# A change to a kernel

A Trainium2 kernel in raw Bass. Each change is traced through the code before it is run; then its result is given, and at the end why.

## The inputs

From the reference program:

~~~python
kernel_name = 'mk_flamingo_gated_d1_seqx_r2_70ffd4'
~~~

The reference program's inputs, by name, type and shape:

~~~text
x: float32 [2, 2048, 512]
ctx_1024: float32 [2, 128, 512]
g_xattn: float32 [1]
g_ffn: float32 [1]
L0_xattn_Wq: float32 [512, 512]
L0_xattn_Wk: float32 [512, 512]
L0_xattn_Wv: float32 [512, 512]
L0_xattn_Wo: float32 [512, 512]
L0_xattn_bq: float32 [512]
L0_xattn_bk: float32 [512]
L0_xattn_bv: float32 [512]
L0_xattn_bo: float32 [512]
L0_ffn_k0: bool [1024, 2048]
L0_ffn_k1: bool [2048, 2048]
L0_ffn_k2: bool [2048, 512]
L0_ffn_s0: float32 []
L0_ffn_s1: float32 []
L0_ffn_s2: float32 []
~~~

## The kernel

This version passes the check below. Parts that the changes do not touch are left out, as marked.

~~~python
from contextlib import ExitStack
import concourse.bass as bass
from concourse import mybir
P = 128
def gated_block_kernel(nc: bass.Bass, x, ctx, g_xattn, g_ffn, Wq, Wk, Wv, Wo, bq, bk, bv, bo,
                       k0, k1, k2, s0, s1, s2, out):
    f32, f16, f8 = mybir.dt.float32, mybir.dt.float16, mybir.dt.float8e5
    u8, u32 = mybir.dt.uint8, mybir.dt.uint32
    ALU = mybir.AluOpType
    ACT = mybir.ActivationFunctionType
    AX = mybir.AxisListType
    TOKENS, D = x.shape
    KEYS_ALL = ctx.shape[0]
    BATCHES = KEYS_ALL // P
    F = k1.shape[0]
    HEAD = 32
    HEADS = D // HEAD
    KT = D // P
    FT = F // P
    G = HEADS // 4
    CHUNK = 256
    TT = CHUNK // P
    CHUNKS = TOKENS // CHUNK
    PER_BATCH = CHUNKS // BATCHES
    U = G * TT
    VW = 2 * HEAD + 2
# ... lines 27 to 35 left out
    SCALE = HEAD ** -0.5
    PAIRS = FT // 2
    GROUPS = PAIRS // 2
    HALF = CHUNK // 2
    QW = 2 * P
# ... lines 41 to 46 left out
    P1, P2, P6, P5, P7, P4, P3 = range(7)
    PLAIN = [(0, (0, 1)), (0, (2, 3)), (0, (4, 5)), (0, (6, 7)), (1, (0, 1, 2)), (1, (3, 4, 5)), (1, (6, 7))]
    PLAIN_ENDS = (3, 6)
    SLOTS = [("L0", i, 0) for i in range(PAIRS)] + [("L2P", GROUPS - 1, h) for h in range(2)]
    for q in range(GROUPS):
        SLOTS += [("L1", q, s) for s in (P1, P2, P6, P5, P7)]
        SLOTS += [("L2", q - 1, h) for h in range(2)] if q else []
        SLOTS += [("L1", q, s) for s in (P4, P3)]
# ... lines 55 to 65 stand in the diff
        weave(15 + 2 * u, "PV", u)
    for t in range(TT):
        weave(28 + 2 * t, "CT", t)
        weave(31 + 2 * t, "WO", t)
        weave(32 + 2 * t, "N2", t)
        weave(33 + 2 * t, "T2", t)
    weave(31, "LOAD", 0)
    for t in range(TT):
# ... lines 74 to 109 stand in the diff
                  "T1": (2, 3), "CT": (2, 3), "WO": (0, 1), "T2": (6, 7)}
    FIRST_BANK = {item: KIND_BANKS[item[0]][item[1] % 2] for item in FIRST_ITEMS if item[0] in KIND_BANKS}
    def user_before(items, bank, item):
        before = [i for i in items[:items.index(item)] if bank.get(i) == bank[item]]
        return before[-1] if before else None
    es = ExitStack()
    with es:
        def sb(name, shape, dt):
            return es.enter_context(nc.sbuf_tensor(name, shape, dt))
        def sem(name):
            return es.enter_context(nc.semaphore(name))
        def pair_of(name):
            return [sem(name + "0"), sem(name + "1")]
        W0 = sb("W0", [P, KT, F], f8)
        W1 = sb("W1", [P, GROUPS, 7, PAIRS, QW], f8)
# ... lines 125 to 128 left out
        V = sb("V", [P, BATCHES, HEADS, VW], f16)
# ... lines 130 to 132 left out
        bq_c, bk_c = sb("bq_c", [P, KT], f32), sb("bk_c", [P, KT], f32)
        bo_b = sb("bo_b", [P, D], f32)
        Y = sb("Y", [P, TT, D], f32)
        X = sb("X", [P, TT, D], f32)
        R = sb("R", [P, TT, D], f32)
        xn = sb("xn", [P, 2, D], f32)
# ... lines 139 to 146 left out
        PT = sb("PT", [P, 2, 8, P], f16)
        pvs = sb("pvs", [P, 2, 4, 2 * HEAD], f32)
        attn = sb("attn", [P, TT, D], f32)
        H0 = sb("H0", [P, 2, PAIRS, 7, HALF], f16)
        Fp = sb("Fp", [P, 3, 8, HALF], f32)
# ... lines 152 to 159 stand in the diff
        halves = sb("halves", [P, 2, TT], f32)
        own_head = sb("own_head", [P, 4], f32)
        nmax = sb("nmax", [P, 2, 4], f32)
# ... lines 163 to 170 stand in the diff
        ctx_f = R[:, :, :]
        ctxT = hT[:, :, :].rearrange("p k n -> p (k n)").bitcast(f32).rearrange("p (k n) -> p k n", k=KT)
        Qst_f = Qst[:, :, :, :].rearrange("p a j n -> p (a j n)").bitcast(f32)
        Kf = [Qst_f[:, n * P:(n + 1) * P] for n in range(BATCHES * KT)]
        F_flat = Fp[:, :, :, :].rearrange("p a b n -> p (a b n)")
        KHL = F_flat[:, 0:KT * BATCHES * P].bitcast(f16).rearrange("p (a k n) -> p a k n", a=2, k=KT)
        Vf = Phl[:, 1].rearrange("p a n -> p (a n)").bitcast(f32)
        Kb = h1[:, :, :, :, :].rearrange("p a b n q -> p (a b n q)").rearrange("p (a k n) -> p a k n", a=2, k=KT)
        bv_b = Phl[:, 0].rearrange("p a n -> p (a n)").bitcast(f32)
        banks = [es.enter_context(nc.psum_tensor(f"bank{n}", [P, 512], f32)) for n in range(8)]
        q_dram = nc.dram_tensor("q_bounce", (G, 2, HEAD, 4, CHUNK), f16, kind="Internal").ap()
        k_dram = nc.dram_tensor("k_bounce", (2, HEAD, KT, 4, BATCHES * P), f16, kind="Internal").ap()
        scalars_in, bq_in, bk_in, bv_in, bo_in, ctx_in, wk_in, wv_in, wq_in, wo_in = (sem(n) for n in (
            "scalars_in", "bq_in", "bk_in", "bv_in", "bo_in", "ctx_in", "wk_in", "wv_in", "wq_in", "wo_in"))
        k0_in, k2_in = sem("k0_in"), sem("k2_in")
        k1_in = [sem(f"k1_in{q}") for q in range(GROUPS)]
        ident_made, ident_zero, v_ones, half_made, masks_made = (
# ... lines 188 to 194 stand in the diff
        wq_hi, wq_lo, wo_hi, wo_lo = sem("wq_hi"), sem("wq_lo"), sem("wo_hi"), sem("wo_lo")
        w0_step, w0_made, w2_made = sem("w0_step"), sem("w0_made"), sem("w2_made")
        w1_signs, w1_made = sem("w1_signs"), [sem(f"w1_made{q}") for q in range(GROUPS)]
        x_loaded, r_copied, out_stored = sem("x_loaded"), sem("r_copied"), sem("out_stored")
        ln_step, ln_mv, ln_var, ln_rstd, n1_ready = (sem(n) for n in (
            "ln_step", "ln_mv", "ln_var", "ln_rstd", "n1_ready"))
        wo_step, wo_mv, wo_var, wo_rstd, n2_ready = (sem(n) for n in (
# ... lines 202 to 223 left out
        tanh_x, tanh_f, _, fin_part, sgn0, _, h_scale, _, _, fin, wo_scale, abs0, abs1 = (
# ... lines 225 to 229 left out
        x_v = x.rearrange("(c p t) d -> c p (t d)", p=P, t=TT)
        out_v = out.rearrange("(c p t) d -> c p (t d)", p=P, t=TT)
        Y_flat, X_flat, R_flat = (b[:, :, :].rearrange("p t d -> p (t d)") for b in (Y, X, R))
        def by_rows(w):
            return w.rearrange("(k p) n -> p k n", p=P)
# ... lines 235 to 237 left out
        def load_k1(engine, q):
            for a in range(2):
                engine.dma_start(
                    W1[:, q, 2 * a:2 * a + 2].rearrange("p b i n -> p (b i) n").bitcast(u32),
                    k1_rows[q, a]).then_inc(k1_in[q], 16)
        @block.sync
# ... lines 244 to 266 stand in the diff
            for a in range(2):
                sp.dma_start(k_dram[a].rearrange("d m j n -> j d m n"), KHL[:, a, :, :]).then_inc(k_kept, 16)
            sp.wait_ge(k_kept, 32)
# ... lines 270 to 272 left out
            def attend(item, a):
# ... lines 274 to 309 left out
                if kind == "LOAD":
                    sp.wait_ge(xb_ready, nth(a, NT, NT - 1))
                    sp.dma_start(Y_flat, x_v[a + 1]).then_inc(x_loaded, 16)
            def keep_x1(a):
                sp.wait_ge(x1_ready, nth(a, NT, NT - 1))
                sp.dma_start(R_flat, X_flat).then_inc(r_copied, 16)
# ... lines 316 to 329 stand in the diff
                        sp.wait_ge(out_stored, nth(f - 1, 16, 15))
                        keep_x1(f)
            store(CHUNKS - 2)
            sp.wait_ge(out_stored, nth(CHUNKS - 2, 16, 15))
            keep_x1(CHUNKS - 1)
            for t in range(TT):
                sp.wait_ge(out_ready, nth(CHUNKS - 1, NT, t))
# ... lines 337 to 340 left out
        def _(pool):
# ... lines 342 to 345 left out
            pool.memset(halves[:, 0, :], -0.5).then_inc(half_made, 1)
            pool.memset(halves[:, 1, :], EPS).then_inc(half_made, 1)
            pool.memset(ones_mask[:, :], 0xbcbcbcbc).then_inc(masks_made, 1)
            pool.memset(eleventh_mask[:, :], 0x90909090).then_inc(masks_made, 1)
# ... lines 350 to 367 stand in the diff
                            own_head[:, :].rearrange("p (j o) -> p j o", o=1).to_broadcast([P, 4, P]),
                            ALU.mult).then_inc(k_masked, 1)
            def add_bias(a, t):
                pool.tensor_tensor(X[:, t, :], Y[:, t, :], bo_b[:, :], ALU.add).then_inc(xb_ready, 1)
            def attend(item, a):
                kind, n = item
                if item == ("LN", TT - 1):
                    pool.wait_ge(ln_mv, a + 1)
                    pool.tensor_tensor(var_eps[:, :], mv[:, :, 1], halves[:, 1, :], ALU.add).then_inc(ln_var, 1)
                    pool.wait_ge(ln_var, a + 1)
                    pool.tensor_tensor(rstd[:, :], var_eps[:, :], halves[:, 0, :], ALU.pow).then_inc(ln_rstd, 1)
# ... lines 379 to 387 stand in the diff
                        pool.wait_ge(x_loaded, 16)
                    add_bias(0, n)
                if kind == "CT" and a:
                    if n == 0:
                        pool.wait_ge(r_copied, nth(a - 1, 16, 15))
                        pool.wait_ge(n2_ready, nth(a - 1, NT, NT - 1))
                        pool.wait_ge(x_loaded, nth(a, 16, 15))
                    add_bias(a, n)
                if kind == "PV" and a:
                    g, t = divmod(n, TT)
                    pool.wait_ge(pv_scaled, nth(a, NU, n))
                    heads = attn[:, t, g * P:(g + 1) * P].rearrange("p (j d) -> p j d", j=4)
                    pool.tensor_tensor(heads, pvs[:, n % 2, :, 0:HEAD], pvs[:, n % 2, :, HEAD:2 * HEAD],
                                       ALU.add).then_inc(attn_ready, 1)
# ... lines 402 to 410 left out
        def _(act):
            def load(to, source, semaphore):
                act.dma_start(to, source).then_inc(semaphore, 16)
            with nc.allow_non_contiguous_dma(reason="two biases of 2 KiB, one feature per row"):
                load(bk_c[:, :], bk.rearrange("(k p) -> p k", p=P), bk_in)
                load(bq_c[:, :], bq.rearrange("(k p) -> p k", p=P), bq_in)
            for n, s in enumerate((g_xattn, g_ffn, s0, s1, s2)):
                load(scal[:, n:n + 1], to_all(s, 1), scalars_in)
            load(bo_b[:, :], to_all(bo, D), bo_in)
# ... lines 420 to 438 stand in the diff
                    act.wait_ge(scalars_in, 5 * 16)
                    nc.scalar.activation(c[:, 0:2], scal[:, 0:2], ACT.Tanh).then_inc(const_tanh, 1)
            def exponents(n, a, bank):
# ... lines 442 to 444 left out
                for j in range(4):
                    last = nc.scalar.activation(
# ... lines 447 to 449 left out
            def query_parts(n, a, bank):
                act.wait_ge(q_done, nth(a, NG, n))
                if a == 0 and n == 0:
                    act.wait_ge(bq_in, 16)
                if a >= 2 and n < 2:
                    act.wait_ge(q_kept[n % 2], nth_sent(a - 1, NG, n + 2, 32))
                if a >= 1 and n >= 2:
                    act.wait_ge(q_kept[n % 2], nth_sent(a, NG, n - 2, 32))
                if a == 1 and n < 2:
                    act.wait_ge(s_done, nth(0, NU, TT * (n + 2) + TT - 1))
                if a == 0 and n >= 2:
                    act.wait_ge(s_done, nth(0, NU, TT * (n - 2) + TT - 1))
                nc.scalar.activation(Qhl[:, n % 2, 0, :], bank[:, 0:CHUNK], ACT.Identity,
                                     bias=bq_c[:, n:n + 1], scale=1 / (XS * WS))
                if a or n:
                    act.wait_ge(q_lo, nth(a, NG, n - 1))
                nc.scalar.activation(Qf[:, :], bank[:, 0:CHUNK], ACT.Identity, bias=bq_c[:, n:n + 1],
                                     scale=1 / (XS * WS)).then_inc(q_split, 1)
            def attend_first(item):
                kind, n = item
                bank = banks[FIRST_BANK[item]] if item in FIRST_BANK else None
                if kind in CUT:
                    act.wait_ge(first_turned, CUT[kind] + n + 1)
                    if kind == "CT":
                        act.wait_ge(q_done, NG)
                    if kind == "T2":
                        act.wait_ge(const_step, 3)
# ... lines 477 to 484 stand in the diff
                    act.wait_ge(p_turned, n + 1)
                    if n >= 2:
                        act.wait_ge(pv_done, n - 1)
                    nc.scalar.activation(PT[:, n % 2, 0:4, :], bank.rearrange("p (j n) -> p j n", j=4),
                                         ACT.Copy, scale=PS).then_inc(p_hi, 1)
            def attend(item, a):
                kind, n = item
                bank = banks[LOOP_BANK[item]] if kind in ON_PE else None
                if kind in CUT:
                    k = CUT[kind] + n
                    if kind == "CT":
                        act.wait_ge(attn_ready, nth(a, NU, (G - 1) * TT + n))
                        source, scale = attn[:, n, :], 1.0
                    elif kind == "T1":
                        act.wait_ge(n1_ready, nth(a, NT, n))
                        source, scale = xn[:, n % 2, :], XS
                    else:
                        act.wait_ge(n2_ready, nth(a, NT, n))
                        source, scale = xn[:, n % 2, :], h_scale
                    if k >= 2:
                        act.wait_ge(crossed[k % 2], nth_sent(a, NX, k - 2))
                    elif a >= 2:
                        act.wait_ge(crossed[k % 2], nth_sent(a - 1, NX, k + NX - 2))
                    nc.scalar.activation(xs[:, k % 2, 0, :], source, ACT.Copy, scale=scale).then_inc(xs_hi, 1)
                if kind == "Q":
                    query_parts(n, a, bank)
                if kind == "S":
                    exponents(n, a, bank)
                if kind == "PS":
                    act.wait_ge(p_ready, nth(a, NU, n))
                    if a == 1 and n < 2:
                        act.wait_ge(v_lo, BATCHES)
                    if n >= 2:
                        act.wait_ge(p_crossed[n % 2], nth_sent(a, NU, n - 2))
                    elif a >= 2:
                        act.wait_ge(p_crossed[n % 2], nth_sent(a - 1, NU, n + NU - 2))
                    nc.scalar.activation(Phl[:, n % 2, 0, :], Pf[:, n % 2, :], ACT.Copy, scale=PS)\
                        .then_inc(p_hi, 1)
# ... lines 523 to 593 left out
            for a, item in FIRST:
# ... lines 595 to 597 left out
                else:
                    attend(item, a)
# ... lines 600 to 605 stand in the diff
        @block.vector
        def _(dve):
            V_ = nc.vector
            def follow_scalars():
# ... lines 610 to 612 left out
                V_.tensor_scalar(c[:, 4:6], c[:, 2:4], 2.0, -1.0, ALU.mult, ALU.add).then_inc(const_step, 1)
# ... lines 614 to 624 left out
            def words(w):
                return w.bitcast(u32)
# ... lines 627 to 640 left out
            def attend_first(item):
# ... lines 642 to 655 left out
                if kind == "PV":
# ... lines 657 to 662 left out
                    V_.tensor_tensor(
                        pvs[:, n % 2, :, :], v[:, :, 0:2 * HEAD],
                        rden[:, n % 2, :].rearrange("p (j o) -> p j o", o=1).to_broadcast([P, 4, 2 * HEAD]),
                        ALU.mult).then_inc(pv_scaled, 1)
# ... lines 667 to 674 stand in the diff
                    if n == 0:
                        dve.wait_ge(x_loaded, nth(a, 16, 15))
                    V_.bn_stats(stats[:, n, :], Y[:, n, :]).then_inc(ln_step, 1)
                    if n == TT - 1:
                        wait_apart(dve, ln_step, nth(a, NT, TT - 1))
                        for t in range(TT):
                            last = V_.bn_aggr(mv[:, t, :], stats[:, t, :])
# ... lines 682 to 687 left out
                if kind in CUT and not first:
# ... lines 689 to 692 left out
                            .then_inc(xs_lo, 1)
                    else:
# ... lines 695 to 701 stand in the diff
                if kind == "S":
                    dve.wait_ge(s_done, nth(a, NU, n))
                    V_.tensor_reduce(nmax[:, n % 2, :], bank[:, :].rearrange("p (j k) -> p j k", j=4),
                                     AX.X, ALU.max, negate=True).then_inc(s_max, 1)
# ... lines 706 to 710 left out
                if kind == "PV" and not first:
# ... lines 712 to 716 left out
                    V_.tensor_tensor(
                        pvs[:, n % 2, :, :], v[:, :, 0:2 * HEAD],
                        rden[:, n % 2, :].rearrange("p (j o) -> p j o", o=1).to_broadcast([P, 4, 2 * HEAD]),
                        ALU.mult).then_inc(pv_scaled, 1)
                if kind == "WO":
                    dve.wait_ge(wo_done, nth(a, NT, n))
                    dve.wait_ge(xb_ready, nth(a, NT, n))
                    V_.scalar_tensor_tensor(out=X[:, n, :], in0=bank[:, :], scalar=wo_scale,
                                            in1=X[:, n, :], op0=ALU.mult, op1=ALU.add)\
                        .then_inc(x1_ready, 1)
# ... lines 727 to 736 stand in the diff
                rows, of = (slice(0, 4), slice(0, 4)) if f == 0 else (slice(0, 7), slice(1, 8))
                V_.tensor_tensor(H0[:, 1, i, rows, :], Fp[:, i % 3, of, :], H0[:, 0, i, rows, :], ALU.subtract)\
                    .then_inc(l0_lo, 1)
            def add(q, s, f, to, bank):
                dve.wait_ge(l1_done, nth(f, NL1, 7 * q + s))
                V_.tensor_tensor(to[:, :, :], banks[bank][:, 0:CHUNK].rearrange("p (j n) -> p j n", j=2),
                                 to[:, :, :], ALU.add).then_inc(l1_sum, 1)
# ... lines 744 to 801 left out
            def prepare(item):
                kind, n = item
                if kind == "CX":
                    dve.wait_ge(ctx_turned, n + 1)
# ... lines 806 to 833 stand in the diff
                        .then_inc(wo_lo, 1)
                if kind == "SCALARS":
                    follow_scalars()
                    follow_sign()
# ... lines 838 to 844 stand in the diff
                                            op1=ALU.bitwise_xor).then_inc(w0_step, 1)
                    dve.wait_ge(w0_step, 2 * n + 2)
                    V_.scalar_tensor_tensor(out=a, in0=b, scalar=7, in1=a, op0=ALU.logical_shift_left,
                                            op1=ALU.bitwise_or).then_inc(w0_made, 1)
            def weight_step(q, step):
                Wg, made = W1[:, q], w1_made[q]
                L11, L12, L21, L22 = (Wg[:, b] for b in range(4))
                if step == 0:
                    dve.wait_ge(k1_in[q], 32)
                    blocks = words(Wg[:, 0:4].rearrange("p b i n -> p (b i n)"))
                    V_.tensor_scalar(blocks, blocks, 7, w1_mask[:, :], ALU.logical_shift_left,
                                     ALU.bitwise_xor).then_inc(w1_signs, 1)
# ... lines 857 to 875 left out
            V_.memset(own_head[:, :], 0.0).then_inc(head_zero, 1)
            dve.wait_ge(head_zero, 1)
            for j in range(4):
                V_.memset(own_head[j * HEAD:(j + 1) * HEAD, j:j + 1], 1.0).then_inc(head_made, 1)
            for a, item in FIRST:
# ... lines 881 to 893 stand in the diff
                    if f < CHUNKS - 1:
                        for ahead, item in woven(s, f):
                            attend(item, f + ahead)
            finish(CHUNKS - 1)
        @block.tensor
        def _(pe):
# ... lines 900 to 907 left out
            def turn_four(bank, of, semaphore):
                for k in range(4):
                    last = turn(bank[:, k * P:(k + 1) * P], of(k), ident[:, :])
                last.then_inc(semaphore, 1)
            def begin(item):
# ... lines 913 to 933 left out
                if kind == "V":
                    if n == 0:
                        pe.wait_ge(wv_in, 16)
                    for k in range(KT):
                        last = mm(bank[:, :], ctxT[:, k, n * P:(n + 1) * P], Wv_f[:, k, :],
# ... lines 939 to 952 left out
                if kind == "Q":
                    if n == 0:
                        pe.wait_ge(wq_lo, KT)
                        pe.wait_ge(first_lo, CUT["T1"] + TT)
                    queries(n, bank)
# ... lines 958 to 964 stand in the diff
                    last.then_inc(s_done, 1)
                if kind == "PV":
# ... lines 967 to 975 left out
            def queries(n, bank):
                for k in range(KT):
# ... lines 978 to 980 left out
                    last = mm(bank[:, 0:CHUNK], w_l, xT[:, k, :], start=False, stop=k == KT - 1)
                last.then_inc(q_done, 1)
            def weighted(n, bank, batch):
                g, t = divmod(n, TT)
                for j in range(4):
                    o, v = bank[:, j * P:j * P + VW - 1], V[:, batch, 4 * g + j, 0:VW - 1]
                    mm(o, PT[:, n % 2, j, :], v, start=True, stop=False)
                    last = mm(o, PT[:, n % 2, 4 + j, :], v, start=False, stop=True)
# ... lines 989 to 996 left out
            def attend(item, a):
                kind, n = item
                if kind not in ON_PE:
                    return
                batch = a // PER_BATCH
                before, since = user_before(LOOP_ITEMS, LOOP_BANK, item), a
                if before is None and a >= 2:
                    before, since = [i for i in LOOP_ITEMS if LOOP_BANK.get(i) == LOOP_BANK[item]][-1], a - 1
                if before is not None:
                    pe.wait_ge(*released(before, since))
                bank = banks[LOOP_BANK[item]]
                if kind == "Q":
                    if n == 0:
                        pe.wait_ge(crossed[0], nth_sent(a, NX, 0))
                        pe.wait_ge(crossed[1], nth_sent(a, NX, 1))
                    queries(n, bank)
                if kind == "S":
                    g, t = divmod(n, TT)
                    if n == 0 and a == 1:
                        pe.wait_ge(k_stacked, 64)
                    if t == 0:
                        pe.wait_ge(q_stacked[g % 2], nth_sent(a, NG, g, 32))
                    for j in range(4):
                        last = mm(bank[:, j * P:(j + 1) * P], Qst[:, g % 2, j, t * P:(t + 1) * P],
                                  Kst[:, 4 * g + j, batch, :], start=True, stop=True)
                    last.then_inc(s_done, 1)
                if kind == "PV":
                    pe.wait_ge(p_crossed[n % 2], nth_sent(a, NU, n))
                    weighted(n, bank, batch)
                if kind == "WO":
                    pe.wait_ge(crossed[n % 2], nth_sent(a, NX, TT + n))
                    projected(n, bank)
            def plain_product(q, s):
                half, pairs = PLAIN[s]
# ... lines 1031 to 1036 left out
                for i in pairs:
                    if q == 0:
                        pe.wait_ge(l0_lo, i + 1)
                    for j in range(2):
                        o = banks[half][:, j * CHUNK:(j + 1) * CHUNK]
                        for b in range(2):
# ... lines 1043 to 1045 left out
                            last = mm(o, w, H0[:, 1, i, 2 * b:2 * b + 2, :], start=False,
                                      stop=i == PAIRS - 1 and b == 1, skip_group_check=True)
                last.then_inc(l1_done, 1)
# ... lines 1049 to 1056 stand in the diff
                            pe.wait_ge(crossed[t % 2], nth_sent(f, NX, 2 * TT + t))
                    if n >= 3:
# ... lines 1059 to 1065 left out
                    for half in range(2):
                        o = banks[n % 3][:, half * CHUNK:(half + 1) * CHUNK]
                        for k in range(KT):
# ... lines 1069 to 1071 left out
                            last = mm(o, w, hT[:, KT + k, :], start=False, stop=k == KT - 1)
# ... lines 1073 to 1076 left out
                if kind == "L1":
# ... lines 1078 to 1096 left out
                    for i in range(PAIRS):
                        if s == P1 and n == 0:
                            pe.wait_ge(l0_lo, nth(f, NP, i))
                        for j in range(2):
                            o = banks[bank][:, j * HALF:(j + 1) * HALF]
                            w = W1[:, n, a_of, i, j * P:(j + 1) * P]
                            first = opens and i == 0 and j == 0
                            mm(o, w, H0[:, 0, i, b_of, :], start=first, stop=False, skip_group_check=True)
                            last = mm(o, w, H0[:, 1, i, b_of, :], start=False, stop=i == PAIRS - 1,
                                      skip_group_check=True)
                    last.then_inc(l1_done, 1)
            def second_feed(q, h, f, once=False):
# ... lines 1109 to 1115 left out
                for t in range(TT):
                    for jj in range(2):
# ... lines 1118 to 1120 left out
                        last = mm(banks[3 + t][:, :], lo, w2, start=False,
                                  stop=q == GROUPS - 1 and h == 1 and jj == 1)
                    if q == GROUPS - 1 and h == 1:
                        last.then_inc(l2_last, 1)
                if not (q == GROUPS - 1 and h == 1):
# ... lines 1126 to 1132 stand in the diff
                for s, slot in enumerate(SLOTS):
                    kind, q, h = slot
                    feed(slot, f)
# ... lines 1136 to 1147 left out
def kernel(**inputs):
# ... lines 1149 to 1154 left out
    for name in _INS:
# ... lines 1156 to 1163 left out
        args.append(nc.dram_tensor(f"in_{name}_dram", a.shape, _mybir.dt.from_np(a.dtype),
# ... lines 1165 to 1171 left out
~~~

## The check

Each version is built for the chip and then run in the instruction-level simulator with its race detector on. The run must end, and the outputs must be finite and agree with the reference within bounds. A version can fail by a data race, a semaphore race, a deadlock, NaN or inf, wrong values, a read of memory that it has not written, or a refusal by the build. The simulator fills memory that was never written with NaN and refuses most reads of bytes that still belong to an earlier tile.

## Change 1, to the kernel above

~~~diff
--- before.py
+++ after.py
@@ -55,11 +55,6 @@
     WEAVE = {}
     def weave(slot, kind, n, ahead=1):
         WEAVE.setdefault(slot, []).append((ahead, (kind, n)))
-    for g, slot in enumerate((1, 3, 5, 7)):
-        weave(slot, "Q", g)
-        weave(slot, "QS", g)
-    for g, slot in enumerate((3, 5, 13, 17)):
-        weave(slot, "QL", g)
     for u in range(U):
         weave(10 + 2 * u, "S", u)
         weave(11 + 2 * u, "PS", u)
@@ -74,36 +69,42 @@
         weave(36 + t, "LN", t, 2)
         weave(38 + t, "N1", t, 2)
         weave(39 + t, "T1", t, 2)
-    LOOP_ITEMS = [item for slot in sorted(WEAVE) for _, item in WEAVE[slot]]
-    LATER = 3
-    WEAVE_0 = {slot + LATER: items for slot, items in WEAVE.items()}
-    for kind in ("LN", "N1", "T1"):
-        for t in range(TT):
-            WEAVE_0.setdefault(0 if kind == "LN" else t, []).append((1, (kind, t)))
+    QUERIES, QUERIES_0 = {}, {}
+    for woven_in, later in ((QUERIES, 0), (QUERIES_0, 3)):
+        for g in range(G):
+            woven_in.setdefault(1 + 2 * g + later, []).extend([(1, ("Q", g)), (1, ("QS", g))])
+        for g, slot in enumerate((3 + later, 5 + later, 13, 17)):
+            woven_in.setdefault(slot, []).append((1, ("QL", g)))
+    QUERIES_0[0] = [(1, (kind, t)) for kind in ("N1", "T1") for t in range(TT)]
+    LOOP_ITEMS = [item for where in (QUERIES, WEAVE) for slot in sorted(where) for _, item in where[slot]]
     def woven(s, f):
-        last = f == CHUNKS - 2
-        return [(ahead, item) for ahead, item in (WEAVE if f else WEAVE_0).get(s, ())
-                if not (last and (ahead == 2 or item[0] == "LOAD"))]
-    FIRST = [(0, (kind, n)) for kind, n in (
-        ("CX", 0), ("CX", 1), ("LN", 0), ("LN", 1), ("N1", 0), ("N1", 1), ("K", 0), ("T1", 0), ("T1", 1), ("K", 1),
-        ("K", 2), ("K", 3), ("KM", 0), ("CUT_Q", 0), ("CUT_Q", 1), ("CUT_Q", 2), ("CUT_Q", 3), ("SCALARS", 0),
-        ("KM", 1), ("Q", 0), ("KM", 2), ("V", 0), ("S", 0), ("Q", 1), ("KM", 3))]
-    BETWEEN = {1: [("XB", 0), ("XB", 1)], 2: [("Q", 2)], 4: [("K", 4), ("Q", 3)], 5: [("K", 5), ("CUT_O", 0)],
-               6: [("K", 6), ("CUT_O", 1), ("W0", 0)], 7: [("K", 7), ("CUT_O", 2), ("W0", 1)],
-               8: [("CUT_O", 3), ("W0", 2)], 9: [("W0", 3)]}
+        items = (QUERIES if f else QUERIES_0).get(s, []) + WEAVE.get(s, [])
+        if f == CHUNKS - 2:
+            items = [(ahead, item) for ahead, item in items if ahead == 1 and item[0] != "LOAD"]
+        return items
+    def first(*items):
+        return [(0, (kind, n)) for kind, n in items]
+    FIRST = first(("LN", 0), ("LN", 1), ("N1", 0), ("N1", 1), ("T1", 0), ("T1", 1), ("CQ", 0), ("CQ", 1), ("CX", 0),
+                  ("CQ", 2), ("CQ", 3), ("CX", 1), ("Q", 0), ("Q", 1), ("QP", 0), ("K", 0), ("KP", 0), ("K", 1),
+                  ("QP", 1), ("KM", 0), ("KP", 1), ("KM", 1), ("S", 0))
+    BETWEEN = {0: first(("V", 0)), 1: first(("VP", 0), ("Q", 2), ("K", 2)),
+               2: first(("QP", 2), ("KP", 2), ("KM", 2), ("SCALARS", 0)), 3: first(("Q", 3), ("K", 3), ("XB", 0)),
+               4: first(("QP", 3), ("KP", 3), ("KM", 3), ("XB", 1), ("CO", 0)),
+               5: first(("K", 4), ("CL", 0), ("CO", 1)), 6: first(("KP", 4), ("K", 5), ("CL", 1), ("CO", 2)),
+               7: first(("KP", 5), ("K", 6), ("CL", 2), ("CO", 3)), 8: first(("KP", 6), ("K", 7), ("CL", 3)),
+               9: first(("KP", 7), ("W0", 0))}
     for k in range(U + 2):
-        FIRST += [(0, (kind, k + ahead)) for kind, ahead in (("S", 1), ("EX", 0), ("PV", -2)) if 0 <= k + ahead < U]
-        FIRST += [(0, item) for item in BETWEEN.get(k, ())]
-        FIRST += [(0, ("PT", k - 1))] if 0 <= k - 1 < U else []
-    FIRST += [(0, ("CT", 0)), (0, ("CT", 1))]
-    FIRST += [(0, item) for item in (("WO", 0), ("WO", 1), ("N2", 0), ("N2", 1))]
-    LAST_V = [(0, ("V", 1))]
-    FIRST_PE = FIRST + LAST_V + [(0, ("T2", 0)), (0, ("T2", 1))]
-    FIRST += [(0, ("T2", 0)), (0, ("T2", 1))] + LAST_V
+        FIRST += first(*((kind, k + ahead) for kind, ahead in (("S", 1), ("EX", 0), ("PV", -2)) if 0 <= k + ahead < U))
+        FIRST += BETWEEN.get(k, [])
+        FIRST += first(("PT", k - 1)) if 0 <= k - 1 < U else []
+        FIRST += first(("CT", k - 8)) if k >= 8 else []
+    FIRST += [(1, ("LN", 0)), (1, ("LN", 1))]
+    FIRST += first(("WO", 0), ("WO", 1), ("N2", 0), ("N2", 1), ("V", 1), ("T2", 0), ("T2", 1))
     FIRST_ITEMS = [item for a, item in FIRST if a == 0]
-    LATE_WEIGHTS = ({0: (0, 0), 2: (0, 1), 4: (1, 0), 6: (0, 2), 8: (0, 3), 10: (2, 0), 11: (1, 1), 13: (1, 2),
-                     15: (1, 3), 17: (0, 4), 18: (3, 0), 19: (2, 1), 21: (2, 2), 23: (2, 3), 27: (1, 4),
-                     29: (3, 1), 31: (3, 2), 33: (3, 3), 36: (2, 4)}, {9: (3, 4)})
+    FIRST_FFN = {0: ("W0", 1), 1: ("W0", 2), 3: ("W0", 3), 5: ("VP", 1)}
+    LATE_WEIGHTS = ({6: (0, 0), 11: (1, 0), 13: (0, 1), 16: (0, 2), 18: (2, 0), 20: (0, 3), 22: (1, 1), 24: (0, 4),
+                     26: (1, 2), 28: (3, 0), 29: (1, 3), 31: (1, 4), 32: (2, 1), 34: (2, 2), 35: (2, 3), 36: (2, 4),
+                     37: (3, 1), 39: (3, 2), 41: (3, 3)}, {9: (3, 4)})
     ON_PE = ("Q", "S", "PV", "WO")
     LOOP_BANK = {item: 5 + n % 3 for n, item in enumerate(i for i in LOOP_ITEMS if i[0] in ON_PE)}
     KIND_BANKS = {"CX": (6, 7), "K": (6, 7), "Q": (6, 7), "V": (4, 4), "S": (0, 1), "PT": (2, 3), "PV": (4, 5),
@@ -152,8 +153,8 @@
         h1 = sb("h1", [P, 2, 2, 4, CHUNK], f16)
         C11, C12, C22 = (sb(n, [P, 2, HALF], f32) for n in ("C11", "C12", "C22"))
         stats = sb("stats", [P, TT, 6], f32)
-        mv = sb("mv", [P, TT, 2], f32)
-        rstd = sb("rstd", [P, TT], f32)
+        mv, mv2 = sb("mv", [P, TT, 2], f32), sb("mv2", [P, TT, 2], f32)
+        rstd, rstd2 = sb("rstd", [P, TT], f32), sb("rstd2", [P, TT], f32)
         var_eps = sb("var_eps", [P, TT], f32)
         ones_mask, eleventh_mask, w1_mask = (sb(n, [P, 1], u32) for n in (
             "ones_mask", "eleventh_mask", "w1_mask"))
@@ -163,8 +164,8 @@
         rden = sb("rden", [P, 2, 4], f32)
         H0_f = H0[:, :, :, :, :].rearrange("p a i b n -> p (a i b n)").bitcast(f32)
         Wk_f = H0_f[:, 0:KT * D].rearrange("p (k n) -> p k n", k=KT)
-        k0_b = H0_f[:, KT * D:KT * D + KT * F // 4].bitcast(u8).rearrange("p (k n) -> p k n", k=KT)
-        Wo_f = H0_f[:, KT * D + KT * F // 4:2 * KT * D + KT * F // 4].rearrange("p (k n) -> p k n", k=KT)
+        Wo_f = H0_f[:, KT * D:2 * KT * D].rearrange("p (k n) -> p k n", k=KT)
+        k0_b = W1[:, :, 4].rearrange("p k i n -> p k (i n)").bitcast(u8)
         Wv_f, Wq_f = (W1[:, q].rearrange("p a i n -> p (a i n)")[:, 0:4 * KT * D].bitcast(f32)
                       .rearrange("p (k n) -> p k n", k=KT) for q in (2, 3))
         k0_a = W0[:, :, :].rearrange("p k n -> p (k n)").bitcast(u8).rearrange("p (k n) -> p k n", k=KT)
@@ -188,7 +189,7 @@
             sem(n) for n in ("ident_made", "ident_zero", "v_ones", "half_made", "masks_made"))
         const_tanh, const_step = sem("const_tanh"), sem("const_step")
         ctx_turned, ctx_taken = sem("ctx_turned"), sem("ctx_taken")
-        head_zero, head_made, k_masked = sem("head_zero"), sem("head_made"), sem("k_masked")
+        head_zero, head_made, k_masked, k_masked_0 = (sem(n) for n in ("head_zero", "head_made", "k_masked", "k_masked_0"))
         k_done, k_float, k_hi, k_lo, k_kept, k_stacked = (sem(n) for n in (
             "k_done", "k_float", "k_hi", "k_lo", "k_kept", "k_stacked"))
         v_done, v_float, v_hi, v_lo = (sem(n) for n in ("v_done", "v_float", "v_hi", "v_lo"))
@@ -244,23 +245,21 @@
         def _(sp):
             def load(to, source, semaphore):
                 sp.dma_start(to, source).then_inc(semaphore, 16)
+            load(Y_flat, x_v[0], x_loaded)
+            load(Wq_f, by_rows(Wq), wq_in)
             load(ctx_f, ctx.rearrange("(b p) d -> p b d", p=P), ctx_in)
-            load(Y_flat, x_v[0], x_loaded)
             load(Wk_f, by_rows(Wk), wk_in)
-            load(Wq_f, by_rows(Wq), wq_in)
             load(Wv_f, by_rows(Wv), wv_in)
             load(Wo_f, by_rows(Wo), wo_in)
             k0_rows = k0.rearrange("(a k p) n -> a p k n", a=2, p=P)
             load(k0_a.bitcast(u32), k0_rows[0], k0_in)
             load(k0_b.bitcast(u32), k0_rows[1], k0_in)
+            load_k1(sp, 0)
             sp.wait_ge(n1_ready, NT)
             sp.wait_ge(xb_ready, NT)
             load(Y_flat, x_v[1], x_loaded)
-            load_k1(sp, 0)
             load(W2[:, :, :].bitcast(u32), by_rows(k2), k2_in)
             load_k1(sp, 1)
-            sp.wait_ge(v_done, BATCHES)
-            load_k1(sp, 2)
             sp.wait_ge(wq_lo, KT)
             load_k1(sp, 3)
             sp.wait_ge(k_lo, BATCHES * KT)
@@ -316,14 +315,14 @@
             def store(f):
                 sp.wait_ge(out_ready, nth(f, NT, NT - 1))
                 sp.dma_start(out_v[f], R_flat).then_inc(out_stored, 16)
-            for a, item in FIRST:
-                if a == 1:
-                    attend(item, 1)
             keep_x1(0)
             for f in range(CHUNKS - 1):
                 for s, slot in enumerate(SLOTS):
                     for ahead, item in woven(s, f):
                         attend(item, f + ahead)
+                    if f == 0 and slot == ("L1", 1, P2):
+                        sp.wait_ge(v_done, BATCHES)
+                        load_k1(sp, 2)
                     if f and slot == ("L2P", GROUPS - 1, 1):
                         store(f - 1)
                     if f and slot == ("L1", 0, P6):
@@ -350,18 +349,15 @@
             pool.memset(V[:, :, :, :], 1.0).then_inc(v_ones, 1)
             def prepare(item):
                 kind, n = item
-                if kind == "K":
+                if kind == "KP":
                     b, m = divmod(n, KT)
                     pool.wait_ge(k_hi, n + 1)
                     pool.tensor_tensor(KHL[:, 1, m, b * P:(b + 1) * P], Kf[n], KHL[:, 0, m, b * P:(b + 1) * P],
                                        ALU.subtract).then_inc(k_lo, 1)
-                if kind == "KM":
+                if kind == "KM" and n:
                     pool.wait_ge(head_made, 4)
+                    pool.wait_ge(k_lo, n + 1)
                     for hl in range(2):
-                        if hl == 0:
-                            pool.wait_ge(k_hi, n + 1)
-                        else:
-                            pool.wait_ge(k_lo, n + 1)
                         pool.tensor_tensor(
                             Kb[:, hl, n, :].rearrange("p (j k) -> p j k", j=4),
                             KHL[:, hl, n, 0:P].rearrange("p (o k) -> p o k", o=1).to_broadcast([P, 4, P]),
@@ -379,9 +375,9 @@
                 if kind == "WO":
                     w = slice(n, n + 1)
                     pool.wait_ge(wo_mv, nth(a, NT, n))
-                    pool.tensor_tensor(var_eps[:, w], mv[:, w, 1], halves[:, 1, w], ALU.add).then_inc(wo_var, 1)
+                    pool.tensor_tensor(var_eps[:, w], mv2[:, w, 1], halves[:, 1, w], ALU.add).then_inc(wo_var, 1)
                     pool.wait_ge(wo_var, nth(a, NT, n))
-                    pool.tensor_tensor(rstd[:, w], var_eps[:, w], halves[:, 0, w], ALU.pow).then_inc(wo_rstd, 1)
+                    pool.tensor_tensor(rstd2[:, w], var_eps[:, w], halves[:, 0, w], ALU.pow).then_inc(wo_rstd, 1)
                 if kind == "XB":
                     if n == 0:
                         pool.wait_ge(const_step, 5)
@@ -420,19 +416,19 @@
             load(bv_b, to_all(bv, D), bv_in)
             def prepare(item):
                 kind, n = item
-                if kind == "K":
+                if kind == "KP":
                     b, m = divmod(n, KT)
                     act.wait_ge(k_float, n + 1)
                     nc.scalar.activation(KHL[:, 0, m, b * P:(b + 1) * P], Kf[n], ACT.Copy).then_inc(k_hi, 1)
-                if kind == "V":
+                if kind == "VP":
                     act.wait_ge(v_float, n + 1)
                     act.wait_ge(v_ones, 1)
                     nc.scalar.activation(V[:, n, :, 0:HEAD], Vf.rearrange("p (h d) -> p h d", h=HEADS),
                                          ACT.Copy, scale=VS).then_inc(v_hi, 1)
-                if kind == "CUT_Q":
+                if kind == "CQ":
                     act.wait_ge(wq_in, 16)
                     nc.scalar.activation(Wq_hi[:, n, :], Wq_f[:, n, :], ACT.Copy, scale=WS).then_inc(wq_hi, 1)
-                if kind == "CUT_O":
+                if kind == "CO":
                     act.wait_ge(wo_in, 16)
                     nc.scalar.activation(Wo_hi[:, n, :], Wo_f[:, n, :], ACT.Copy, scale=WS).then_inc(wo_hi, 1)
                 if kind == "SCALARS":
@@ -477,8 +473,8 @@
                     to, scale = (hT, h_scale) if kind == "T2" else (xT, XS if kind == "T1" else 1.0)
                     nc.scalar.activation(to[:, 0:KT, n * P:(n + 1) * P], bank.rearrange("p (k n) -> p k n", k=KT),
                                          ACT.Copy, scale=scale).then_inc(first_hi, 1)
-                if kind == "Q":
-                    query_parts(n, 0, bank)
+                if kind == "QP":
+                    query_parts(n, 0, banks[FIRST_BANK["Q", n]])
                 if kind == "EX":
                     exponents(n, 0, banks[FIRST_BANK["S", n]])
                 if kind == "PT":
@@ -600,6 +596,8 @@
             for f in range(CHUNKS):
                 for s, slot in enumerate(SLOTS):
                     feed(slot, f)
+                    if f == 0 and s in FIRST_FFN:
+                        prepare(FIRST_FFN[s])
                     if f < CHUNKS - 1:
                         for ahead, item in woven(s, f):
                             attend(item, f + ahead)
@@ -667,8 +665,9 @@
                     dve.wait_ge(pv_scaled, n + 1)
                     V_.tensor_tensor(heads, pvs[:, n % 2, :, 0:HEAD], pvs[:, n % 2, :, HEAD:2 * HEAD], ALU.add)\
                         .then_inc(attn_ready, 1)
-            def attend(item, a, first=False):
+            def attend(item, a):
                 kind, n = item
+                first = a == 0
                 of = FIRST_BANK if first else LOOP_BANK
                 bank = banks[of[item]] if kind in ON_PE else None
                 if kind == "LN":
@@ -695,7 +694,7 @@
                         V_.scalar_tensor_tensor(
                             out=xs[:, k % 2, 1, :], in0=xn[:, n % 2, :], scalar=XS if kind == "T1" else h_scale,
                             in1=xs[:, k % 2, 0, :], op0=ALU.mult, op1=ALU.subtract).then_inc(xs_lo, 1)
-                if kind == "Q":
+                if kind == ("QP" if first else "Q"):
                     dve.wait_ge(q_split, nth(a, NG, n))
                     V_.tensor_tensor(Qhl[:, n % 2, 1, :], Qf[:, :], Qhl[:, n % 2, 0, :], ALU.subtract)\
                         .then_inc(q_lo, 1)
@@ -727,10 +726,10 @@
                     dve.wait_ge(x1_ready, nth(a, NT, n))
                     V_.bn_stats(stats[:, n, :], X[:, n, :]).then_inc(wo_step, 1)
                     wait_apart(dve, wo_step, nth(a, NT, n))
-                    V_.bn_aggr(mv[:, n, :], stats[:, n, :]).then_inc(wo_mv, 1)
+                    V_.bn_aggr(mv2[:, n, :], stats[:, n, :]).then_inc(wo_mv, 1)
                 if kind == "N2":
                     dve.wait_ge(wo_rstd, nth(a, NT, n))
-                    V_.tensor_scalar(xn[:, n, :], X[:, n, :], mv[:, n, 0:1], rstd[:, n:n + 1],
+                    V_.tensor_scalar(xn[:, n, :], X[:, n, :], mv2[:, n, 0:1], rstd2[:, n:n + 1],
                                      ALU.subtract, ALU.mult).then_inc(n2_ready, 1)
             def pair_lo(i, f):
                 dve.wait_ge(l0_hi, nth(f, NP, i))
@@ -806,28 +805,37 @@
                     V_.tensor_copy(ctxT[:, :, n * P:(n + 1) * P],
                                    banks[FIRST_BANK[item]][:, :].rearrange("p (k n) -> p k n", k=KT))\
                         .then_inc(ctx_taken, 1)
-                if kind == "K":
+                if kind == "KP":
                     if n == 0:
                         dve.wait_ge(bk_in, 16)
                     dve.wait_ge(k_done, n + 1)
-                    V_.tensor_scalar(Kf[n], banks[FIRST_BANK[item]][:, 0:P], bk_c[:, n % KT:n % KT + 1], SCALE,
+                    V_.tensor_scalar(Kf[n], banks[FIRST_BANK["K", n]][:, 0:P], bk_c[:, n % KT:n % KT + 1], SCALE,
                                      ALU.add, ALU.mult).then_inc(k_float, 1)
-                if kind == "V":
+                if kind == "VP":
                     if n == 0:
                         dve.wait_ge(bv_in, 16)
                     dve.wait_ge(v_done, n + 1)
-                    V_.tensor_tensor(Vf, banks[FIRST_BANK[item]][:, :], bv_b, ALU.add).then_inc(v_float, 1)
+                    V_.tensor_tensor(Vf, banks[FIRST_BANK["V", n]][:, :], bv_b, ALU.add).then_inc(v_float, 1)
                     dve.wait_ge(v_hi, n + 1)
                     V_.scalar_tensor_tensor(
                         out=V[:, n, :, HEAD:2 * HEAD], in0=Vf.rearrange("p (h d) -> p h d", h=HEADS),
                         scalar=VS, in1=V[:, n, :, 0:HEAD], op0=ALU.mult, op1=ALU.subtract)\
                         .then_inc(v_lo, 1)
-                if kind == "CUT_Q":
+                if kind == "KM" and n == 0:
+                    dve.wait_ge(head_made, 4)
+                    for hl in range(2):
+                        dve.wait_ge(k_lo if hl else k_hi, 1)
+                        V_.tensor_tensor(
+                            Kb[:, hl, 0, :].rearrange("p (j k) -> p j k", j=4),
+                            KHL[:, hl, 0, 0:P].rearrange("p (o k) -> p o k", o=1).to_broadcast([P, 4, P]),
+                            own_head[:, :].rearrange("p (j o) -> p j o", o=1).to_broadcast([P, 4, P]),
+                            ALU.mult).then_inc(k_masked_0, 1)
+                if kind == "CQ":
                     dve.wait_ge(wq_hi, n + 1)
                     V_.scalar_tensor_tensor(out=Wq_lo[:, n, :], in0=Wq_f[:, n, :], scalar=WS,
                                             in1=Wq_hi[:, n, :], op0=ALU.mult, op1=ALU.subtract)\
                         .then_inc(wq_lo, 1)
-                if kind == "CUT_O":
+                if kind == "CL":
                     dve.wait_ge(wo_hi, n + 1)
                     V_.scalar_tensor_tensor(out=Wo_lo[:, n, :], in0=Wo_f[:, n, :], scalar=WS,
                                             in1=Wo_hi[:, n, :], op0=ALU.mult, op1=ALU.subtract)\
@@ -838,7 +846,8 @@
                 if kind == "W0":
                     if n == 0:
                         dve.wait_ge(k0_in, 32)
-                    a, b = words(k0_a[:, n, :]), words(k0_b[:, n, :])
+                    a, b = (words(w).rearrange("p k (h n) -> p k h n", h=2)[:, :, :, n * QW // 4:(n + 1) * QW // 4]
+                            for w in (k0_a, k0_b))
                     V_.tensor_scalar(a, a, 6, None, ALU.logical_shift_left).then_inc(w0_step, 1)
                     dve.wait_ge(w0_step, 2 * n + 1)
                     V_.scalar_tensor_tensor(out=a, in0=b, scalar=6, in1=a, op0=ALU.logical_shift_left,
@@ -881,13 +890,15 @@
                 prepare(item)
                 if a == 0:
                     attend_first(item)
-                attend(item, a, a == 0)
+                attend(item, a)
             for f in range(CHUNKS):
                 for s, slot in enumerate(SLOTS):
+                    if f == 0 and s in FIRST_FFN:
+                        prepare(FIRST_FFN[s])
                     feed(slot, f)
                     if f < 2 and s in LATE_WEIGHTS[f]:
                         weight_step(*LATE_WEIGHTS[f][s])
-                    if f == 0 and s == 12:
+                    if f == 0 and s == 14:
                         last_weights()
                     if f and slot == ("L2P", GROUPS - 1, 1):
                         finish(f - 1)
@@ -958,7 +969,10 @@
                 if kind == "S":
                     g, t = divmod(n, TT)
                     pe.wait_ge(q_lo, g + 1)
-                    pe.wait_ge(k_masked, 2 * g + 2)
+                    if g == 0:
+                        pe.wait_ge(k_masked_0, 2)
+                    else:
+                        pe.wait_ge(k_masked, 2 * g)
                     for i, (hl_q, hl_k) in enumerate(((0, 0), (1, 0), (0, 1), (1, 1))):
                         last = mm(bank[:, :], Qhl[:, g % 2, hl_q, t * P:(t + 1) * P], Kb[:, hl_k, g, :],
                                   start=i == 0, stop=i == 3)
@@ -1049,8 +1063,9 @@
             def feed(slot, f):
                 kind, n, s = slot
                 if kind == "L0":
+                    if f == 0 and n % 2 == 0:
+                        pe.wait_ge(w0_made, n // 2 + 1)
                     if n == 0 and f == 0:
-                        pe.wait_ge(w0_made, KT)
                         pe.wait_ge(first_lo, NX)
                     if n == 0 and f:
                         for t in range(TT):
@@ -1126,7 +1141,7 @@
                     last.then_inc(l2_done, 1)
                 else:
                     pe.nop(nofuse=True).then_inc(l2_done, 1)
-            for a, item in FIRST_PE:
+            for a, item in FIRST:
                 if a == 0:
                     begin(item)
             for f in range(CHUNKS):
~~~

### Trace

1. Inventory, in diff order.
- `WEAVE`/`QUERIES`/`QUERIES_0`: the Q, QS, QL items get their own tables. WEAVE is no longer shifted by 3 at f=0.
- `FIRST`/`BETWEEN`: the prologue is reordered. Q splits into Q/QP, K into K/KP, V into V/VP, and CUT_Q/CUT_O into CQ, CO, CL. CT moves into the k loop and LN of chunk 1 is added. `FIRST_PE` goes.
- `FIRST_FFN` and `LATE_WEIGHTS`: weight steps move to other FFN slots.
- `mv2`, `rstd2`: new small SBUF tensors.
- `Wo_f` and `k0_b`: new aliases, in H0 and in W1 block 4.
- `k_masked_0`: new semaphore, with KM 0 moved to Vector.
- sync: load order changes, `load_k1(sp, 2)` moves to slot ("L1", 1, P2), and the FIRST loop goes.
- pool, act, vector: handlers are renamed to the new kinds.
- W0: sliced by columns over all k. PE: waits `w0_made` per two pairs.
- KIND_BANKS is context and does not change.

2. Sizes. The printed shapes fit D=512, KT=4, HEADS=16, G=4, TT=2, U=8, F=2048, PAIRS=8, GROUPS=4. SLOTS has 8+2+7+3·9=44 entries. The highest weave slot is 39+1=40, so every item lands.

3. Aliases. Is `k0_b` clear of `Wv_f` and `Wq_f`? One W1 block is 8·256=2048 bytes. The two floats take 4·4·512=8192 bytes, which is blocks 0..3, and `k0_b` is block 4. `load_k1` writes only blocks 0..3. Step (0,1) at slot 13 follows W0 3 at slot 3 on the same engine. `Wo_f` starts where `Wk_f` ends and stays within H0. No overlap.

4. W0. A row has 512 words, viewed as 2×256, and `n*QW//4` gives slices of 64, so four slices cover it. The operand has three free dimensions (4, 2, 64). The Trainium skill describes operands as a 4-D layout apart from the partitions, and `s3s3d3_tt` as three 3-D patterns, so this closes for shape. Whether L0 pair n reads columns n·128 and 1024+n·128 is in left-out lines.

5. `load_k1(sp, 2)`. Vector at slot 18 waits `k1_in[2]` ≥ 32. Sync reaches that load at slot 17+1=18, after items woven up to 18. Slot 17 has QL 3, PS 3 and PV 1, of which Vector serves PS 3 and PV 1 before slot 18; slot 18 has only S 4. The final load follows `v_done` ≥ 2. No cycle is visible here.

6. LN of chunk 1 now runs before WO of chunk 0, with no N1 between. Would WO overwrite its statistics? `mv2` and `rstd2` are separate from `mv` and `rstd`, and N2 reads the new names. `var_eps` is shared: Pool issues its `pow` read before the next `add` write, and each core serves its own partitions in instruction order, but no wait covers that read. The values survive in that order; whether the race detector accepts it without a wait is left open.

7. Start of FIRST, banks 6 and 7. Order: CX 0 (6), CX 1 (7), Q 0 (6), Q 1 (7), QP 0, K 0 (6), KP 0, K 1 (7), QP 1, KM 0, KP 1. K 0 on PE needs bank 6 from QP 0. K 1 needs bank 7 from QP 1, which ACT reaches after QP 0 and KP 0; KP 0 needs K 0, already issued. This part progresses. S 0 waits `k_masked_0` ≥ 2, which Vector's KM 0 raises twice.

8. Main loop, written out.
- k=0: S 1, EX 0, V 0.
- k=1: S 2, EX 1, VP 0, Q 2, K 2, PT 0.
- k=2: S 3, EX 2, PV 0, QP 2, KP 2, KM 2, SCALARS, PT 1.
- k=3: S 4, EX 3, PV 1, Q 3, K 3, XB 0, PT 2.

9. Banks at k=1. FIRST_BANK takes `KIND_BANKS[item[0]][item[1] % 2]`. Q 2 gives (6, 7)[0]=6 and K 2 gives (6, 7)[0]=6. Q 2 fills `bank[:, 0:CHUNK]`, and KP later reads K 2 from `[:, 0:P]` of that bank, so the columns overlap. K 2 must not start before QP 2 has read Q 2. The last user of bank 6 in FIRST_ITEMS before K 2 is Q 2, which `user_before` returns. PE's wait in `begin` is in left-out lines, but its purpose is to wait for that user's release. Only `query_parts(2, ...)` reads Q 2's bank, through two activations, the second raising `q_split`.

10. Can ACT reach QP 2? ACT walks FIRST in order. At k=1 it does EX 1, then VP 0 (V 0 is already issued), then PT 0, whose handler begins `act.wait_ge(p_turned, n + 1)`, so `p_turned` ≥ 1. Only then come EX 2 and QP 2 at k=2.

11. Who raises `p_turned` to 1? PE's transposes for PT 0. PE walks `for a, item in FIRST` with `begin(item)`: S 2, Q 2, K 2, PT 0. The transposes come after K 2. The cycle is: PE at K 2 waits for QP 2 to release bank 6; ACT's QP 2 stands behind its PT 0; ACT's PT 0 waits for PE's PT 0; PE's PT 0 stands behind K 2.

12. Is there a way out? The wait is a sequencer wait in PE's own stream, and the Trainium skill (TensorE) has MATMULs start in program order, with only LDWEIGHTS pulled ahead, so PT 0 cannot pass K 2. ACT's queue is strict FIFO. QP is handled only in ACT's `attend_first` (its Vector half needs `q_split`), so no other engine can free the bank. Before the change the Q item did both matmul and evacuation, and the last Q/K pair, K 4 (bank 6) then Q 3 (bank 7), was in different banks; no K stood between a Q and its evacuation in the same bank.

13. The same shape recurs at k=3: Q 3 and K 3 both use bank 7, PT 2 follows K 3 on PE, and QP 3 waits in k=4 behind ACT's PT 2. K 5 and K 6 alternate banks, with KP between, and do not repeat it.

14. Remaining places. LATE_WEIGHTS puts step 0 of each q at slots 6, 11, 18, 28, before q's L1 slots at 10, 17, 26, 35. Whether chunk 0's plain products need only step 0 is in left-out lines. VP 1 holds bank 4 until slot 5, before the first L2 slot at 22, and `PS` waits `v_lo` ≥ 2 before Phl is reused. T2 writes hT only after PE has passed V 1, the last reader of `ctxT`.

15. Weighing. The cycle at k=1 is met first and does not depend on timing, as every link is program order or a semaphore wait. The unseen link is PE's bank-release wait in `begin`; without it K 2 would overwrite Q 2 in a race, so no clean run follows either way. The forecast is a deadlock in the prologue, with PE stopped at K 2 and ACT at PT 0.

Verdict before the run: it deadlocks (chance of passing: 8 in 100).

### Result

The version was refused by the build.

~~~text
AssertionError: scalar_tensor_tensor: in0 lowers to [[14336, 128], [3584, 4], [256, 2], [1, 64]], which has 3 free dimensions of more than one element; the compiler back end takes at most two besides the partition dimension (contiguous dimensions merge: slice or rearrange the operand so that they do, or issue one scalar_tensor_tensor per outer index) (the compiler back end: "ScalarTensorTensor instruction requires 2D or 3D inputs")
  line 1184, in kernel: gated_block_kernel(nc, *args, out)
  line 604, in gated_block_kernel: @block.vector
  line 890, in _: prepare(item)
  line 853, in prepare: V_.scalar_tensor_tensor(out=a, in0=b, scalar=6, in1=a, op0=ALU.logical_shift_left,
~~~

## Why change 1 failed

Another version passed the same check. Against the failing version (the hunks that bear on the fault; 3 others are left out):

~~~diff
--- before.py
+++ after.py
@@ -846,15 +847,17 @@
                 if kind == "W0":
                     if n == 0:
                         dve.wait_ge(k0_in, 32)
-                    a, b = (words(w).rearrange("p k (h n) -> p k h n", h=2)[:, :, :, n * QW // 4:(n + 1) * QW // 4]
-                            for w in (k0_a, k0_b))
-                    V_.tensor_scalar(a, a, 6, None, ALU.logical_shift_left).then_inc(w0_step, 1)
-                    dve.wait_ge(w0_step, 2 * n + 1)
-                    V_.scalar_tensor_tensor(out=a, in0=b, scalar=6, in1=a, op0=ALU.logical_shift_left,
-                                            op1=ALU.bitwise_xor).then_inc(w0_step, 1)
-                    dve.wait_ge(w0_step, 2 * n + 2)
-                    V_.scalar_tensor_tensor(out=a, in0=b, scalar=7, in1=a, op0=ALU.logical_shift_left,
-                                            op1=ALU.bitwise_or).then_inc(w0_made, 1)
+                    for half in range(2):
+                        first_word = half * F // 8 + n * QW // 4
+                        a, b = (words(w)[:, :, first_word:first_word + QW // 4] for w in (k0_a, k0_b))
+                        step = 4 * n + 2 * half
+                        V_.tensor_scalar(a, a, 6, None, ALU.logical_shift_left).then_inc(w0_step, 1)
+                        dve.wait_ge(w0_step, step + 1)
+                        V_.scalar_tensor_tensor(out=a, in0=b, scalar=6, in1=a, op0=ALU.logical_shift_left,
+                                                op1=ALU.bitwise_xor).then_inc(w0_step, 1)
+                        dve.wait_ge(w0_step, step + 2)
+                        V_.scalar_tensor_tensor(out=a, in0=b, scalar=7, in1=a, op0=ALU.logical_shift_left,
+                                                op1=ALU.bitwise_or).then_inc(w0_made, 1)
             def weight_step(q, step):
                 Wg, made = W1[:, q], w1_made[q]
                 L11, L12, L21, L22 = (Wg[:, b] for b in range(4))
@@ -1064,7 +1067,7 @@
                 kind, n, s = slot
                 if kind == "L0":
                     if f == 0 and n % 2 == 0:
-                        pe.wait_ge(w0_made, n // 2 + 1)
+                        pe.wait_ge(w0_made, n + 2)
                     if n == 0 and f == 0:
                         pe.wait_ge(first_lo, NX)
                     if n == 0 and f:
~~~

The change gives W0 operands cut by columns over all k: `words(w).rearrange("p k (h n) -> p k h n", h=2)[:, :, :, n * QW // 4:(n + 1) * QW // 4]`. `k0_b` is now `W1[:, :, 4]`. One group of W1 is 7·8·256 = 14336 bytes, or 3584 words, so its four rows lie 3584 words apart. Each row gives two runs of 64 words, 256 apart. The operand lowers to `[3584, 4], [256, 2], [1, 64]`. The steps 3584 and 256 do not merge, because 2·256 = 512. `scalar_tensor_tensor` takes at most two free dimensions of more than one element; that rule comes from the message.

`out=a` and `in1=a` have rows of 512 words, so 4 and 2 merge into `[256, 8], [1, 64]`. Only `b` breaks the rule. The kernel before the change used `k0_b[:, n, :]`, one run of 512 words.

The repair loops `for half in range(2)` and slices `[:, :, first_word:first_word + QW // 4]`, leaving `[3584, 4], [1, 64]`. That cures the operand. `w0_made` now rises twice per n, and PE waits `n + 2` for n = 0, 2, 4, 6, which is 2, 4, 6, 8.

On a chip. The build refuses this version, so no program exists and nothing reaches a chip.

The trace in hindsight. Step 4 went wrong. It counted "three free dimensions (4, 2, 64)" correctly for `b`, then closed with "this closes for shape", resting on the general 4-D layout and on `s3s3d3_tt`, which the skill page gives as three 3-D patterns. Neither states the limit of `scalar_tensor_tensor`. Working out the steps 3584, 256 and 1 from the shape of `W1` would have shown that `b` does not merge, while `a` does.

Steps 9 to 13 argue a bank deadlock at K 2. No run reached it, and PE's release wait in `begin` is not printed, so it stays not run. Whether the passing version keeps that pairing of banks is not shown in the printed hunks. Even if real, it would come after the build's refusal, so step 15 was wrong to say that the cycle "is met first", and the forecast named the wrong failure.

Step 6 rested the shared `var_eps` on Pool's order per core. Whether the race detector would object to the shared one is not run.

To carry over. When a change re-slices or re-aliases an operand, write out its lowered steps and counts, merge what merges, and compare the free dimensions left with the limit of that very instruction; `scalar_tensor_tensor` takes two.
